# A change to a kernel

A Trainium2 kernel in raw Bass. Each change is traced through the code before it is run; then its result is given, and at the end why.

## The inputs

The reference program's inputs, by name, type and shape:

~~~text
x: float32 [32, 128, 128]
ctx_1024: float32 [32, 128, 128]
g_xattn: float32 [2]
g_ffn: float32 [2]
L0_xattn_w_sim: float32 [384]
L0_xattn_b_sim: float32 [1]
L0_xattn_W_qv: float32 [512, 128]
L0_xattn_b_qv: float32 [128]
L0_ffn_gate_weight: float32 [64, 128]
L0_ffn_e_bias: float32 [64]
L0_ffn_w1: float32 [64, 64, 128]
L0_ffn_w2: float32 [64, 128, 64]
L0_ffn_w3: float32 [64, 64, 128]
L0_ffn_shared_gate: float32 [128, 128]
L0_ffn_shared_up: float32 [128, 128]
L0_ffn_shared_down: float32 [128, 128]
L1_xattn_Wq: float32 [128, 128]
L1_xattn_bq: float32 [128]
L1_xattn_Wk: float32 [128, 128]
L1_xattn_bk: float32 [128]
L1_xattn_Wv: float32 [128, 128]
L1_xattn_bv: float32 [128]
L1_xattn_Wo: float32 [128, 128]
L1_xattn_bo: float32 [128]
L1_ffn_router_w: float32 [8, 128]
L1_ffn_router_bias: float32 [8]
L1_ffn_sw1: float32 [128, 256]
L1_ffn_sw3: float32 [128, 256]
L1_ffn_sw2: float32 [256, 128]
L1_ffn_ew1: float32 [8, 128, 128]
L1_ffn_ew2: float32 [8, 128, 128]
~~~

## The kernel

This version passes the check below. Parts that the changes do not touch are left out, as marked.

~~~python
from contextlib import ExitStack
import concourse.bass as bass
from concourse import mybir
F32 = mybir.dt.float32
BF16 = mybir.dt.bfloat16
I32 = mybir.dt.int32
ALU = mybir.AluOpType
ACT = mybir.ActivationFunctionType
AX = mybir.AxisListType
P = 128
NT = 32
QT = 4
NQ = NT // QT
E0 = 64
# ... lines 15 to 17 left out
NPAIR = E0 // 2
# ... lines 19 to 21 left out
EPS = 1e-5
# ... lines 23 to 27 left out
def at(t, n=P):
    return slice(t * n, (t + 1) * n) if isinstance(t, int) else bass.ds(t * n, n)
def after(eng, sem, t, per=1):
    if isinstance(t, int) and t < 0:
        return
    eng.wait_ge(sem, t * per + per)
def hold(eng, passed):
    eng.sem_inc(passed, 1)
def pipeline(eng, count, ring, stages):
    last = max(lag for lag, _ in stages)
    first = -(-(last + ring) // ring) * ring
    turns = (count - first) // ring
    def one(s):
        for lag, step in stages:
            t = s - lag
            if 0 <= t < count:
                step(t, t % ring, t // ring)
    for s in range(first):
        one(s)
    with eng.Fori(0, turns) as i:
        for v in range(ring):
            for lag, step in stages:
                c = first + v - lag
                step(i * ring + c, c % ring, i + c // ring)
    for s in range(first + turns * ring, count + last):
        one(s)
def build(nc, A, out, dbg=None):
    ctx = ExitStack()
    with ctx:
# ... lines 57 to 59 left out
        def sem(name):
            if name not in sems:
                sems[name] = ctx.enter_context(nc.semaphore(name))
            return sems[name]
        bank = [ctx.enter_context(nc.psum_tensor(f"bank{k}", [P, 512], F32)) for k in range(8)]
        rows_dram = nc.dram_tensor("token_rows", (NT * P, ROW), F32).ap()
        acc_dram = [nc.dram_tensor(f"expert_sums{j}", (NROWS, P), F32).ap() for j in range(2)]
        x_all = sb("x_all", NT * P)
        xT_all = sb("xT_all", NT * P)
        kT_all = sb("kT_all", NT * P)
        v_all = sb("v_all", NT * P)
# ... lines 71 to 96 left out
        bk = sb("bk", 1)
# ... lines 98 to 101 left out
        wT = sb("wT", 8 * P)
        GATE, SG, SU, SD, WQ, WK, WV, WO = range(8)
# ... lines 104 to 113 left out
        arena = sb("arena", 26200)
        used = [0]
        def carve(cols, dt=F32):
            words = cols if dt in (F32, I32) else (cols + 1) // 2
            a = arena[:, used[0]:used[0] + words]
            used[0] += words
            assert used[0] <= 26200, used[0]
            return a if dt == F32 else a.bitcast(dt)
        RA = 4
        ctx_in = [carve(P) for _ in range(RA)]
        xn = [carve(P) for _ in range(RA)]
        eT = [carve(P) for _ in range(RA)]
        cT = [carve(P) for _ in range(RA)]
        cw = [carve(P) for _ in range(RA)]
        st = [carve(6) for _ in range(RA)]
        mv = [carve(2) for _ in range(RA)]
        ve = [carve(1) for _ in range(RA)]
# ... lines 131 to 148 left out
        st1 = [carve(6) for _ in range(RA)]
        mv1 = [carve(2) for _ in range(RA)]
        ve1 = [carve(1) for _ in range(RA)]
        rstd1 = [carve(1) for _ in range(RA)]
        xn1 = [carve(P) for _ in range(RA)]
        xn1T = [carve(P) for _ in range(RA)]
        end_a = used[0]
        logits = carve(NT * E0)
# ... lines 157 to 187 left out
        gidx = carve(E0, I32)
# ... lines 189 to 212 stand in the diff
        a1 = [carve(P) for _ in range(2)]
        x2 = [carve(P) for _ in range(2)]
        cst = [carve(6) for _ in range(2)]
        cmv = [carve(2) for _ in range(2)]
        cve = [carve(1) for _ in range(2)]
# ... lines 218 to 232 left out
        RD = 4
        dst = [carve(6) for _ in range(RD)]
        dmv = [carve(2) for _ in range(RD)]
        dve_ = [carve(1) for _ in range(RD)]
# ... lines 237 to 252 left out
        fh = [carve(512) for _ in range(2)]
# ... lines 254 to 261 stand in the diff
        block = ctx.enter_context(nc.Block())
        IDENT_OK, ZEROS_OK, ROWV_OK, WCOL_OK, CONSTS_OK = 2, 5, 6, 8, 31
        BQV_OK, WQV_OK, BO_OK, WO_OK, SD_OK, HEAD_OK, SW_OK = 1, 2, 3, 4, 5, 6, 8
        @block.sync
        def _(sp):
            xd = A["x"].rearrange("t p d -> p t d")
            xv = x_all[:, :].rearrange("p (t d) -> p t d", d=P)
# ... lines 269 to 274 left out
                         allow_slow_non_contiguous=True).then_inc(sem("cols_in"), 16)
            for name, dst_ in (("L1_xattn_bq", bq), ("L1_xattn_bk", bk), ("L1_xattn_bv", bv)):
                sp.dma_start(dst_[:, :], A[name].rearrange("(p c) -> p c", c=1)).then_inc(sem("cols_in"), 16)
# ... lines 278 to 281 left out
            for name, k in (("L0_ffn_shared_gate", SG), ("L0_ffn_shared_up", SU), ("L0_ffn_shared_down", SD),
                            ("L1_xattn_Wq", WQ), ("L1_xattn_Wk", WK), ("L1_xattn_Wv", WV), ("L1_xattn_Wo", WO)):
                sp.dma_start(wn[:, k, :], A[name]).then_inc(sem("wnat_in"), 16)
            sp.dma_start(rw_nat[0:E1, :], A["L1_ffn_router_w"]).then_inc(sem("wnat_in"), 16)
            sp.dma_start(xv[:, 8:NT, :], xd[:, 8:NT, :]).then_inc(sem("x_rest"), 16)
            def ctx_tile(t, u, r):
                after(sp, sem("hqT_done"), t - RA)
                sp.dma_start(ctx_in[u], A["ctx_1024"][t:t + 1, :, :].rearrange("t p d -> p (t d)") if isinstance(t, int)
                             else A["ctx_1024"][bass.ds(t, 1), :, :].rearrange("t p d -> p (t d)")
                             ).then_inc(sem(f"ctx_in{u}"), 16)
# ... lines 292 to 298 stand in the diff
                for k in range(3):
                    sp.dma_start(av[:, k * 1408:(k + 1) * 1408], zeros[:, :]).then_inc(sem("acc_zero"), 16)
            sp.dma_start(sw1[:, :], A["L1_ffn_sw1"]).then_inc(sem("w_late"), 16)
            sp.dma_start(sw3[:, :], A["L1_ffn_sw3"]).then_inc(sem("w_late"), 16)
            sp.dma_start(sw2[:, :].rearrange("p (c n) -> p c n", c=2),
                         A["L1_ffn_sw2"].rearrange("(c p) n -> p c n", p=P)).then_inc(sem("w_late"), 16)
            sp.dma_start(ew1[:, :].rearrange("p (e n) -> p e n", e=E1),
# ... lines 306 to 320 stand in the diff
            def expert_weights(t, u, r):
                after(sp, sem("w2T_psum"), t - 2)
                for w, dst_ in (("L0_ffn_w1", w1n), ("L0_ffn_w3", w3n)):
                    src = A[w].rearrange("e f d -> (e f) d")
                    sp.dma_start(dst_[u], src[at(t), :]).then_inc(sem(f"w_in{u}"), 16)
                src = A["L0_ffn_w2"]
                e2 = src[2 * t:2 * t + 2] if isinstance(t, int) else src[bass.ds(t * 2, 2)]
# ... lines 328 to 339 left out
                sp.wait_ge(sem("y_added"), 1 + ((q * E1 + E1) * QT))
# ... lines 341 to 344 left out
            if dbg:
                for k, v in dbg.items():
                    sp.dma_start(v, {"x_all": x_all, "kT_all": kT_all, "v_all": v_all, "slot_tok": slot_tok, "cnt": cnt,
# ... lines 348 to 350 left out
        def _(pool):
            k = [0]
            def link(ins):
# ... lines 354 to 359 stand in the diff
            assert k[0] == IDENT_OK
# ... lines 361 to 367 left out
            pool.wait_ge(sem("cols_in"), 16 * 4)
# ... lines 369 to 404 left out
            def a_pow(t, u, r):
                after(pool, sem("ve_done"), t, 3)
                pool.tensor_tensor(rstd[u], ve[u], half_pow[:, 0:1], ALU.pow).then_inc(sem("rstd_done"), 1)
            def a_gmax(t, u, r):
# ... lines 409 to 411 left out
            def a_bias(t, u, r):
                after(pool, sem("x1_done"), t - RA)
                if isinstance(t, int) and t == 0:
                    pool.wait_ge(sem("scaled"), BQV_OK)
                pool.tensor_tensor(xb[u], x_all[:, at(t)], bqv_row[:, :], ALU.add).then_inc(sem("xb_done"), 1)
            def a_pow1(t, u, r):
                after(pool, sem("ve1_done"), t, 3)
                pool.tensor_tensor(rstd1[u], ve1[u], half_pow[:, 0:1], ALU.pow).then_inc(sem("rstd1_done"), 1)
            def a_keep(t, u, r):
# ... lines 421 to 432 stand in the diff
                for j in range(QT):
                    c = q * (QT * E0) + j * E0
                    pool.wait_ge(sem("s_done"), q * QT + (j + 1))
                    pool.tensor_tensor(s_bf[:, bass.ds(c + E0, E0)], s_bf[:, bass.ds(c, E0)],
                                       m_bf[:, bass.ds(c, E0)], ALU.add).then_inc(sem("s_done"), 1)
            for s_ in ("acc_zero",):
                pool.wait_ge(sem(s_), 16 * 6)
            pool.wait_ge(sem("wr_out"), 16)
# ... lines 441 to 447 stand in the diff
                                            in_offset=bass.IndirectOffsetOnAxis(ap=gi[u][:, j:j + 1], axis=0)
                                            ).then_inc(sem(f"xe_in{u}"), 16)
            def scatter(t, u, r):
                after(pool, sem("ye_done"), t)
                for j in range(2):
                    after(pool, sem(f"acc_done{j}"), t - 1, 16)
                    hold(pool, sem("pool_passed"))
# ... lines 455 to 462 stand in the diff
                after(pool, sem("x2_done"), t - 2)
                pool.tensor_tensor(x2[u], a0[u], a1[u], ALU.add).then_inc(sem("x2a"), 1)
                after(pool, sem("x2a"), t)
                pool.tensor_tensor(x_all[:, at(t)], x2[u], x_all[:, at(t)], ALU.add).then_inc(sem("x2_done"), 1)
            def c_pow(t, u, r):
                after(pool, sem("cve_done"), t, 3)
                pool.tensor_tensor(crs[u], cve[u], half_pow[:, 0:1], ALU.pow).then_inc(sem("crs_done"), 1)
# ... lines 470 to 486 left out
                after(pool, sem("dve_done"), t, 3)
# ... lines 488 to 493 left out
        def _(pe):
            def T(dst_, src, n=P):
                return pe.transpose(dst_, src, ident[0:n, 0:n])
# ... lines 497 to 510 left out
            pe.wait_ge(sem("scaled"), BO_OK)
            pe.wait_ge(sem("scaled"), WQV_OK)
            def a_T(t, u, r):
# ... lines 514 to 519 left out
            def a_S(t, u, r):
# ... lines 521 to 526 left out
            def a_PT(t, u, r):
# ... lines 528 to 530 left out
            def a_HC(t, u, r):
# ... lines 532 to 536 left out
            def a_HQ(t, u, r):
# ... lines 538 to 540 left out
            def a_OUT(t, u, r):
# ... lines 542 to 548 left out
                after(pe, sem("ehT_done"), t)
# ... lines 550 to 580 stand in the diff
            pe.wait_ge(sem("x1_done"), NT)
# ... lines 582 to 587 left out
            with pe.Fori(0, NQ) as q:
                pe.wait_ge(sem("s_done"), q * QT + (QT + 1))
                pe.wait_ge(sem("key_done"), 1 + (q))
# ... lines 591 to 601 left out
                m.then_inc(sem("lists_psum"), 1)
            pe.wait_ge(sem("s_done"), NT + 1)
            pe.wait_ge(sem("key_done"), 1 + (NQ))
            pe.matmul(bank[5][:, 0:E0], ones_bf[:, :], s_bf[:, NT * E0:(NT + 1) * E0], start=True, stop=True
                      ).then_inc(sem("cnt_psum"), 1)
# ... lines 607 to 634 stand in the diff
                after(pe, sem("w2T_done"), t - 1, 2)
                T(bank[1][:, 0:P], w2n[u]).then_inc(sem("w2T_psum"), 1)
            def b_X(t, u, r):
                after(pe, sem(f"xe_in{u}"), r, 32)
                after(pe, sem("xeT_done"), t - 1)
                T(bank[2][:, 0:P], xe[u][:, 0:P])
                T(bank[2][:, P:2 * P], xe[u][:, ROW:ROW + P]).then_inc(sem("xeT_psum"), 1)
            def b_H(t, u, r):
# ... lines 643 to 649 left out
            def b_HT(t, u, r):
                after(pe, sem("hh_done"), t)
                after(pe, sem("hhT_done"), t - 1)
                T(bank[4][:, 0:P], hh[u]).then_inc(sem("hhT_psum"), 1)
            def b_Y(t, u, r):
                after(pe, sem("hhT_done"), t)
# ... lines 656 to 662 stand in the diff
                after(pe, sem("cxn_done"), t)
                after(pe, sem("cxT_done"), t - 1)
                T(bank[0][:, 0:P], cxn[u]).then_inc(sem("cxT_psum"), 1)
            def c_Q(t, u, r):
                after(pe, sem("cxT_done"), t)
                after(pe, sem("qm_done"), t - 1)
                pe.matmul(bank[1][:, 0:P], wT[:, WQ * P:(WQ + 1) * P], cxT[u], start=True, stop=True
# ... lines 670 to 709 left out
            pe.wait_ge(sem("scaled"), WO_OK)
# ... lines 711 to 733 left out
            pe.wait_ge(sem("scaled"), SW_OK)
            with pe.Fori(0, NQ) as q:
                xq = xT_all[:, bass.ds(q * 512, 512)]
                for c in range(2):
                    pe.wait_ge(sem("fh_done"), 1 + (q * 2 + c))
# ... lines 739 to 741 left out
                pe.wait_ge(sem("fh_done"), 1 + (q * 2 + 2))
                pe.wait_ge(sem("fx_done"), 1 + (q))
# ... lines 744 to 747 left out
                m.then_inc(sem("fy_psum"), 1)
            pe.wait_ge(sem("fx_done"), 1 + (NQ))
            with pe.Fori(0, NQ) as q:
                xq = xT_all[:, bass.ds(q * 512, 512)]
                def up(e):
                    if e >= 0:
                        pe.wait_ge(sem("eh_done"), 1 + (q * E1 + (e - 1) if e >= 1 else q * E1))
# ... lines 755 to 757 left out
                    pe.wait_ge(sem("eh_done"), 1 + (q * E1 + (e + 1)))
                    if e >= 1:
                        pe.wait_ge(sem("y_added"), 1 + ((q * E1 + (e - 1)) * QT))
                    else:
                        pe.wait_ge(sem("y_added"), 1 + (q * (E1 * QT)))
# ... lines 763 to 765 left out
                    m.then_inc(sem("ey_psum"), 1)
# ... lines 767 to 772 left out
        def _(act):
# ... lines 774 to 778 left out
            act.activation(wT[:, 0:E0], bank[0][:, 0:E0], ACT.Copy).then_inc(sem("wT_done"), 1)
            act.activation(wT[:, P:4 * P], bank[0][:, P:4 * P], ACT.Copy).then_inc(sem("wT_done"), 1)
            act.activation(wT[:, 4 * P:8 * P], bank[1][:, :], ACT.Copy).then_inc(sem("wT_done"), 1)
            act.activation(rwT[:, 0:E1], bank[2][:, 0:E1], ACT.Copy).then_inc(sem("wT_done"), 1)
# ... lines 783 to 788 stand in the diff
                after(act, sem("max_steps"), t, 3)
                after(act, sem("prn_done"), t - RA)
                act.activation(pr[u], bank[1][:, 0:P], ACT.Exp, bias=nb[u], accum_out=ssum[u]
                               ).then_inc(sem("pr_done"), 1)
            def a_eb(t, u, r):
                after(act, sem("ngmax_done"), t)
                after(act, sem("hc_psum"), t - RA)
                act.activation(eb[u], msim[u].broadcast_to([P, P]), ACT.Exp, bias=ngmax[u]).then_inc(sem("eb_done"), 1)
            def a_prn(t, u, r):
# ... lines 798 to 800 left out
            def a_pT(t, u, r):
# ... lines 802 to 804 left out
            def a_hq(t, u, r):
                after(act, sem("hqT_done"), t)
                after(act, sem("out_psum"), t - RA)
                act.activation(hq[u], bank[3][:, 0:P], ACT.Copy).then_inc(sem("hq_done"), 1)
            def a_x1T(t, u, r):
                after(act, sem("xn1T_psum"), t)
                after(act, sem("lg_psum"), t - RA)
                after(act, sem("xT_kept"), t - RA)
# ... lines 813 to 844 stand in the diff
                act.activation(w13T[u].rearrange("p (e k f) -> p k e f", e=2, k=2),
                               bank[0][:, 0:2 * P].rearrange("p (k e f) -> p k e f", k=2, e=2), ACT.Copy
                               ).then_inc(sem("w13T_done"), 1)
            def b_xeT(t, u, r):
                after(act, sem("xeT_psum"), t)
                after(act, sem("h_psum"), t - 2)
                act.activation(xeT[u], bank[2][:, 0:2 * P], ACT.Copy).then_inc(sem("xeT_done"), 1)
            def b_silu(t, u, r):
                after(act, sem("h_psum"), t)
                after(act, sem("hh_done"), t - 2)
                act.activation(sil[u].rearrange("p (e f) -> p e f", e=2),
                               bank[3][:, 0:2 * P].rearrange("p (e k f) -> p e k f", e=2, k=2)[:, :, 0, :], ACT.Silu
                               ).then_inc(sem("sil_done"), 1)
            def b_hhT(t, u, r):
# ... lines 859 to 865 stand in the diff
                act.activation(cxT[u], bank[0][:, 0:P], ACT.Copy).then_inc(sem("cxT_done"), 1)
# ... lines 867 to 895 left out
                    act.wait_ge(sem("fh_done"), 1 + (q * 2 + c))
# ... lines 897 to 900 left out
                    act.wait_ge(sem("ey_psum"), 1 + (q * E1 + (e - 1) if e >= 1 else q * E1))
                    act.activation(eh[e % 2], bank[5 + e % 2][:, :], ACT.Gelu).then_inc(sem("eh_done"), 1)
        @block.vector
        def _(dve):
# ... lines 905 to 914 left out
                              ).then_inc(sem("scaled"), 1)
            dve.wait_ge(sem("wqv_in"), 16)
            dve.tensor_scalar(wqv[:, :], wqv[:, :], th[:, 0:1], None, ALU.mult).then_inc(sem("scaled"), 1)
            dve.wait_ge(sem("bvo_psum"), 1)
            link(dve.tensor_tensor(bo_row[:, :], bank[3][:, 0:P], rowv[:, BO:BO + P], ALU.add))
            dve.tensor_scalar(bo_row[:, :], bo_row[:, :], th[:, 1:2], None, ALU.mult).then_inc(sem("scaled"), 1)
            dve.tensor_scalar(wT[:, WO * P:(WO + 1) * P], wT[:, WO * P:(WO + 1) * P], th[:, 1:2], None, ALU.mult
                              ).then_inc(sem("scaled"), 1)
            dve.tensor_scalar(wT[:, SD * P:(SD + 1) * P], wT[:, SD * P:(SD + 1) * P], th[:, 2:3], None, ALU.mult
                              ).then_inc(sem("scaled"), 1)
            dve.wait_ge(sem("pool_setup"), CONSTS_OK)
            link(dve.tensor_scalar(imod8[:, :], imod8[:, :], 7, None, ALU.bitwise_and))
# ... lines 927 to 944 stand in the diff
                dve.tensor_scalar(xn[u], x_all[:, at(t)], mv[u][:, 0:1], rstd[u], ALU.subtract, ALU.mult
                                  ).then_inc(sem("xn_done"), 1)
            def a_cw(t, u, r):
                dve.wait_ge(sem("eT_done"), t * 2 + 1)
                after(dve, sem("sim_psum"), t - RA)
                dve.tensor_scalar(cw[u], cT[u], wcol[:, 2:3], wcol[:, 0:1], ALU.mult, ALU.add
                                  ).then_inc(sem("cw_done"), 1)
# ... lines 952 to 959 stand in the diff
            def a_rs(t, u, r):
                after(dve, sem("pr_done"), t)
                dve.reciprocal(rs[u], ssum[u]).then_inc(sem("rs_done"), 1)
# ... lines 963 to 973 stand in the diff
            def a_eh(t, u, r):
                after(dve, sem("hq_done"), t)
                dve.tensor_tensor(ehT[u], eT[u], hq[u], ALU.mult).then_inc(sem("ehT_done"), 1)
            def a_x1(t, u, r):
# ... lines 978 to 993 stand in the diff
            link(dve.tensor_tensor(v3(sfc, E0), v3(sc, E0), eb_b, ALU.add))
# ... lines 995 to 1029 left out
                hold(dve, sem("dve_passed"))
# ... lines 1031 to 1034 left out
                hold(dve, sem("dve_passed"))
# ... lines 1036 to 1043 left out
                hold(dve, sem("dve_passed"))
# ... lines 1045 to 1047 left out
                hold(dve, sem("dve_passed"))
# ... lines 1049 to 1075 left out
                                         ).then_inc(sem("key_done"), 1)
                dve.wait_ge(sem("key_done"), 1 + (q + 1))
# ... lines 1078 to 1081 left out
                dve.wait_ge(sem("lists_psum"), 1 + (q))
# ... lines 1083 to 1100 left out
            dve.wait_ge(sem("lists_psum"), 1 + (NQ))
# ... lines 1102 to 1121 left out
            link(dve.tensor_scalar(slot_row[:, :], slot_tok[:, :], dump_row[:, 0:1], None, ALU.subtract))
            link(dve.tensor_tensor(slot_row[:, :], slot_row[:, :], filled[:, :], ALU.mult))
# ... lines 1124 to 1138 stand in the diff
                after(dve, sem("w2T_psum"), t)
                after(dve, sem("y_psum"), t - 2)
                dve.tensor_copy(w2T[u][0:F0, 0:P], bank[1][0:F0, 0:P]).then_inc(sem("w2T_done"), 1)
                dve.tensor_copy(w2T[u][F0:P, P:2 * P], bank[1][F0:P, 0:P]).then_inc(sem("w2T_done"), 1)
            def b_hh(t, u, r):
                after(dve, sem("sil_done"), t)
                after(dve, sem("hhT_psum"), t - 2)
                dve.tensor_tensor(hh[u].rearrange("p (e f) -> p e f", e=2),
                                  bank[3][:, 0:2 * P].rearrange("p (e k f) -> p e k f", e=2, k=2)[:, :, 1, :],
                                  sil[u].rearrange("p (e f) -> p e f", e=2), ALU.mult).then_inc(sem("hh_done"), 1)
            def b_gi(t, u, r):
                after(dve, sem(f"xe_in{u}"), r - 1, 32)
                dve.tensor_copy(gi[u], gidx[:, at(t, 2)]).then_inc(sem("gi_done"), 1)
# ... lines 1152 to 1158 stand in the diff
                    col = j * ROW + P + e
                    w = xe[u][:, col:col + 1] if isinstance(t, int) else xe[u][:, bass.ds(col, 1)]
# ... lines 1161 to 1171 stand in the diff
                dve.tensor_scalar(cxn[u], x_all[:, at(t)], cmv[u][:, 0:1], crs[u], ALU.subtract, ALU.mult
# ... lines 1173 to 1181 left out
            def c_max(t, u, g):
                dve.wait_ge(sem("s_psum"), t * 4 + (g + 1))
                dve.tensor_reduce(smax[u][:, g * 4:g * 4 + 4], bank[2 + g % 2][:, :].rearrange("p (h k) -> p h k", h=4),
                                  AX.X, ALU.max).then_inc(sem("smax_done"), 1)
# ... lines 1186 to 1199 left out
            def c_x3(t, u, r):
                after(dve, sem("c_out_psum"), t)
# ... lines 1202 to 1208 stand in the diff
            ])
# ... lines 1210 to 1225 stand in the diff
            dve.wait_ge(sem("dsc_done"), 1)
            link(dve.tensor_tensor(selv[:, :, 0:8], v3(dsc, E1),
                                   rowv[:, RB:RB + E1].rearrange("p (a e) -> p a e", a=1).broadcast_to([P, NT, E1]),
                                   ALU.add))
# ... lines 1230 to 1248 left out
            with dve.Fori(0, NQ) as q:
                for c in range(2):
                    dve.wait_ge(sem("fg_done"), q * 2 + (c + 1))
                    dve.wait_ge(sem("fy_psum"), 1 + (q))
                    dve.tensor_tensor(fh[c], bank[3][:, :], fg[c], ALU.mult).then_inc(sem("fh_done"), 1)
                dve.wait_ge(sem("fy_psum"), 1 + (q + 1))
                xq = x_all[:, bass.ds(q * 512, 512)]
                dve.tensor_tensor(xq, bank[4][:, :], xq, ALU.add).then_inc(sem("fx_done"), 1)
            dve.wait_ge(sem("fx_done"), 1 + (NQ))
            with dve.Fori(0, NQ) as q:
                for e in range(E1):
                    dve.wait_ge(sem("ey_psum"), 1 + (q * E1 + (e + 1)))
                    dve.wait_ge(sem("y_added"), 1 + ((q * E1 + e) * QT))
# ... lines 1262 to 1265 left out
                                                 op0=ALU.mult, op1=ALU.add).then_inc(sem("y_added"), 1)
# ... lines 1267 to 1286 left out
~~~

## The check

Each version is built for the chip and then run in the instruction-level simulator with its race detector on. The run must end, and the outputs must be finite and agree with the reference within bounds. A version can fail by a data race, a semaphore race, a deadlock, NaN or inf, wrong values, a read of memory that it has not written, or a refusal by the build. The simulator fills memory that was never written with NaN and refuses most reads of bytes that still belong to an earlier tile.

## Change 1, to the kernel above

~~~diff
--- before.py
+++ after.py
@@ -189,24 +189,21 @@
         sidx = carve(E0, I32)
         end_r = used[0]
         used[0] = 0
-        RB_ = 2
-        w1n = [carve(P) for _ in range(RB_)]
-        w3n = [carve(P) for _ in range(RB_)]
-        w2n = [carve(P) for _ in range(RB_)]
-        w13T = [carve(2 * P) for _ in range(RB_)]
-        w2T = [carve(2 * P) for _ in range(RB_)]
+        RB_ = 4
+        w1n = [carve(P) for _ in range(2)] * 2
+        w3n = [carve(P) for _ in range(2)] * 2
+        w2n = [carve(P) for _ in range(2)] * 2
+        w13T = [carve(2 * P) for _ in range(2)] * 2
+        w2T = [carve(2 * P) for _ in range(2)] * 2
         xe = [carve(2 * ROW) for _ in range(RB_)]
-        xeT = [carve(2 * P) for _ in range(RB_)]
-        sil = [carve(P) for _ in range(RB_)]
-        hh = [carve(P) for _ in range(RB_)]
-        hhT = [carve(P) for _ in range(RB_)]
+        xeT = [carve(2 * P) for _ in range(2)] * 2
+        sil = [carve(P) for _ in range(2)] * 2
+        hh = [carve(P) for _ in range(2)] * 2
+        hhT = [carve(P) for _ in range(2)] * 2
         ye = [carve(2 * P) for _ in range(RB_)]
         gi = [carve(2, I32) for _ in range(RB_)]
         si = [carve(2, I32) for _ in range(RB_)]
-        kv_in = [carve(P) for _ in range(2)]
-        kv_T = [carve(P) for _ in range(2)]
-        sh_s = [carve(512) for _ in range(2)]
-        sh_h = [carve(512) for _ in range(2)]
+        sh_s, sh_u, sh_h, sh_y = (carve(512) for _ in range(4))
         assert used[0] <= end_a
         used[0] = end_a
         a0 = [carve(P) for _ in range(2)]
@@ -254,8 +251,8 @@
         fg = [carve(512) for _ in range(2)]
         eh = [carve(512) for _ in range(2)]
         assert used[0] <= end_a
-        FREE_AT_START = dict(pe=("lists_psum", "ey_psum", "fy_psum"), act=("eh_done",),
-                             dve=("key_done", "shh_done", "shx_done", "fh_done", "fx_done", "y_added"))
+        FREE_AT_START = dict(pe=("lists_psum", "ey_psum", "fy_psum"), act=("eh_done", "shu_done", "shy_done"),
+                             pool=("shh_done", "shx_done"), dve=("key_done", "fh_done", "fx_done", "y_added"))
         def start(eng, name):
             for n in FREE_AT_START[name]:
                 eng.sem_inc(sem(n), 1)
@@ -292,7 +289,7 @@
             def rows_out(t, u, r):
                 after(sp, sem("xn1_done"), t)
                 sp.dma_start(rows_dram[at(t), 0:P], xn1[u]).then_inc(sem(f"rows_out{u}"), 16)
-            pipeline(sp, NT, RA, [(0, ctx_tile), (3, rows_out)])
+            pipeline(sp, NT, RA, [(0, ctx_tile), (4, rows_out)])
             sp.wait_ge(sem("pool_setup"), ZEROS_OK)
             for acc in acc_dram:
                 av = acc.rearrange("(p r) d -> p (r d)", p=P)
@@ -306,15 +303,9 @@
                          A["L1_ffn_ew1"].rearrange("e p n -> p e n")).then_inc(sem("w_late"), 16)
             sp.dma_start(ew2[:, :].rearrange("p (e n) -> p e n", e=E1),
                          A["L1_ffn_ew2"].rearrange("e p n -> p e n")).then_inc(sem("w_late"), 16)
-            def kv_tile(t, u, r):
-                after(sp, sem("kvT"), t - 2)
-                sp.dma_start(kv_in[u], A["ctx_1024"][t:t + 1, :, :].rearrange("t p d -> p (t d)") if isinstance(t, int)
-                             else A["ctx_1024"][bass.ds(t, 1), :, :].rearrange("t p d -> p (t d)")
-                             ).then_inc(sem(f"ctx_in{u}"), 16)
             sp.wait_ge(sem("lg_done"), NT)
             for u in range(RA):
                 sp.wait_ge(sem(f"rows_out{u}"), 16 * (NT // RA))
-            pipeline(sp, NT, 2, [(0, kv_tile)])
             sp.wait_ge(sem("wr_done"), 1)
             sp.dma_start(rows_dram[:, P:ROW].rearrange("(t p) e -> p t e", p=P),
                          wr.rearrange("p (t e) -> p t e", e=E0)).then_inc(sem("wr_out"), 16)
@@ -354,6 +345,7 @@
                 k[0] += 1
                 ins.then_inc(sem("pool_setup"), 1)
                 pool.wait_ge(sem("pool_setup"), k[0])
+            start(pool, "pool")
             link(pool.memset(ident[:, :], 0.0))
             link(pool.affine_select(out=ident[:, :], in_=ident[:, :], compare_op=ALU.not_equal, fill=1.0, base=0,
                                pattern=[[-1, P]], channel_multiplier=1))
@@ -421,12 +413,18 @@
                 after(pool, sem("xn1T_done"), t)
                 pool.tensor_copy(xT_all[:, at(t)], xn1T[u]).then_inc(sem("xT_kept"), 1)
             pool.wait_ge(sem("x_rest"), 16)
-            pipeline(pool, NT, RA, [(0, a_pow), (1, a_gmax), (2, a_pow1), (1, a_bias), (3, a_keep)])
+            pipeline(pool, NT, RA, [(2, a_gmax), (4, a_pow1), (3, a_bias), (5, a_keep), (0, a_pow)])
             pool.wait_ge(sem("lg_done"), NT)
             pool.wait_ge(sem("xn1T_psum"), NT)
             pool.wait_ge(sem("out_psum"), NT)
             for u in range(2):
                 pool.memset(w2T[u], 0.0).then_inc(sem("w2T_zero"), 1)
+            with pool.Fori(0, NQ) as q:
+                pool.wait_ge(sem("shu_done"), 1 + (q + 1))
+                pool.tensor_tensor(sh_h, sh_s, sh_u, ALU.mult).then_inc(sem("shh_done"), 1)
+                pool.wait_ge(sem("shy_done"), 1 + (q + 1))
+                xq = x_all[:, bass.ds(q * 512, 512)]
+                pool.tensor_tensor(xq, xq, sh_y, ALU.add).then_inc(sem("shx_done"), 1)
             pool.memset(s_bf[:, 0:E0], 0.0).then_inc(sem("s_done"), 1)
             with pool.Fori(0, NQ) as q:
                 pool.wait_ge(sem("m_done"), q + 1)
@@ -441,7 +439,7 @@
             pool.wait_ge(sem("idx_done"), 2)
             def gather(t, u, r):
                 after(pool, sem("gi_done"), t)
-                after(pool, sem("ye_done"), t - 2)
+                after(pool, sem("ye_done"), t - RB_)
                 for j in range(2):
                     hold(pool, sem("pool_passed"))
                     pool.indirect_dma_start(out=xe[u][:, j * ROW:(j + 1) * ROW], out_offset=None, in_=rows_dram,
@@ -455,8 +453,7 @@
                     pool.indirect_dma_start(out=acc_dram[j], out_offset=bass.IndirectOffsetOnAxis(ap=si[u][:, j:j + 1], axis=0),
                                             in_=ye[u][:, j * P:(j + 1) * P], in_offset=None, compute_op=ALU.add,
                                             bounds_check=NROWS - 1, oob_is_err=True).then_inc(sem(f"acc_done{j}"), 16)
-            pipeline(pool, NPAIR, 2, [(2, scatter), (0, gather)])
-            pool.wait_ge(sem("k_done"), NT)
+            pipeline(pool, NPAIR, RB_, [(3, scatter), (0, gather)])
             pool.wait_ge(sem("v_done"), NT)
             def c_sum(t, u, r):
                 after(pool, sem(f"sums_in{u}"), r, 32)
@@ -550,31 +547,37 @@
                 pe.matmul(b, ehT[u], wqv[:, 2 * P:3 * P], start=False, stop=True).then_inc(sem("out_psum"), 1)
             def a_XT(t, u, r):
                 after(pe, sem("xn1_done"), t)
-                after(pe, sem("xn1T_done"), t - 1)
+                after(pe, sem("lg_done"), t - 1)
                 T(bank[6][:, 0:P], xn1[u]).then_inc(sem("xn1T_psum"), 1)
             def a_LG(t, u, r):
                 after(pe, sem("xn1T_done"), t)
-                after(pe, sem("lg_done"), t - 1)
-                pe.matmul(bank[7][:, 0:P], xn1T[u], wT[:, GATE * P:(GATE + 1) * P], start=True, stop=True
+                pe.matmul(bank[6][:, P:2 * P], xn1T[u], wT[:, GATE * P:(GATE + 1) * P], start=True, stop=True
                           ).then_inc(sem("lg_psum"), 1)
-            pipeline(pe, NT, RA, [(0, a_T), (2, a_OUT), (1, a_PT), (1, a_HC), (3, a_XT), (0, a_S), (1, a_HQ),
-                                  (3, a_LG)])
+            def a_KV(t, u, r):
+                after(pe, sem("v_done"), t - 1)
+                b = bank[7]
+                pe.matmul(b[:, 0:P], wT[:, WK * P:(WK + 1) * P], cT[u], start=True, stop=True)
+                pe.matmul(b[:, P:2 * P], cT[u], wT[:, WV * P:(WV + 1) * P], start=True, stop=True
+                          ).then_inc(sem("kv_psum"), 1)
+            pipeline(pe, NT, RA, [(2, a_S), (4, a_OUT), (3, a_PT), (1, a_T), (5, a_XT), (3, a_HC), (3, a_HQ),
+                                  (2, a_KV), (5, a_LG)])
+            pe.wait_ge(sem("xT_kept"), NT)
             pe.wait_ge(sem("eT_done"), 2 * NT)
             pe.wait_ge(sem("pr_done"), NT)
             pe.wait_ge(sem("pT_done"), NT)
-            def kv_T_(t, u, r):
-                pe.wait_ge(sem(f"ctx_in{u}"), 16 * (NT // RA) + r * 16 + 16)
-                after(pe, sem("kvT_done"), t - 1)
-                T(bank[0][:, 0:P], kv_in[u]).then_inc(sem("kvT"), 1)
-            def kv_K(t, u, r):
-                after(pe, sem("kvT_done"), t)
-                after(pe, sem("k_done"), t - 1)
-                pe.matmul(bank[1][:, 0:P], wT[:, WK * P:(WK + 1) * P], kv_T[u], start=True, stop=True
-                          ).then_inc(sem("k_psum"), 1)
-                after(pe, sem("v_done"), t - 1)
-                pe.matmul(bank[2][:, 0:P], kv_T[u], wT[:, WV * P:(WV + 1) * P], start=True, stop=True
-                          ).then_inc(sem("v_psum"), 1)
-            pipeline(pe, NT, 2, [(0, kv_T_), (1, kv_K)])
+            pe.wait_ge(sem("scaled"), SD_OK)
+            with pe.Fori(0, NQ) as q:
+                xq = xT_all[:, bass.ds(q * 512, 512)]
+                pe.wait_ge(sem("shu_done"), 1 + q)
+                pe.matmul(bank[0][:, :], wT[:, SG * P:(SG + 1) * P], xq, start=True, stop=True)
+                pe.matmul(bank[1][:, :], wT[:, SU * P:(SU + 1) * P], xq, start=True, stop=True
+                          ).then_inc(sem("sh_psum"), 1)
+                pe.wait_ge(sem("shh_done"), 1 + (q + 1))
+                pe.wait_ge(sem("shy_done"), 1 + q)
+                for j in range(QT):
+                    m = pe.matmul(bank[2][:, j * P:(j + 1) * P], sh_h[:, j * P:(j + 1) * P],
+                                  wT[:, SD * P:(SD + 1) * P], start=True, stop=True)
+                m.then_inc(sem("shy_psum"), 1)
             pe.wait_ge(sem("pool_setup"), CONSTS_OK)
             pe.wait_ge(sem("lg_done"), NT)
             pe.wait_ge(sem("xn1T_done"), NT)
@@ -607,28 +610,10 @@
             pe.wait_ge(sem("tbl_done"), 1)
             pe.wait_ge(sem("hq_done"), NT)
             pe.matmul(bank[3][:, :], same8[:, :], tbl[2][:, :], start=True, stop=True).then_inc(sem("slot_psum"), 1)
-            pe.wait_ge(sem("xT_kept"), NT)
-            pe.wait_ge(sem("k_done"), NT)
-            pe.wait_ge(sem("v_done"), NT)
-            pe.wait_ge(sem("kvT_done"), NT)
-            with pe.Fori(0, NQ // 2) as i:
-                for u in range(2):
-                    q = i * 2 + u
-                    xq = xT_all[:, bass.ds(q * 512, 512)]
-                    pe.wait_ge(sem("shh_done"), 1 + (q))
-                    pe.matmul(bank[0][:, :], wT[:, SG * P:(SG + 1) * P], xq, start=True, stop=True)
-                    pe.matmul(bank[1][:, :], wT[:, SU * P:(SU + 1) * P], xq, start=True, stop=True
-                              ).then_inc(sem("sh_psum"), 1)
-                    pe.wait_ge(sem("shh_done"), 1 + (q + 1))
-                    pe.wait_ge(sem("shx_done"), 1 + (q))
-                    for j in range(QT):
-                        m = pe.matmul(bank[2][:, j * P:(j + 1) * P], sh_h[u][:, j * P:(j + 1) * P],
-                                      wT[:, SD * P:(SD + 1) * P], start=True, stop=True)
-                    m.then_inc(sem("shy_psum"), 1)
-            pe.wait_ge(sem("shx_done"), 1 + (NQ))
+            pe.wait_ge(sem("shy_done"), 1 + NQ)
             pe.wait_ge(sem("slot_done"), 1)
             def b_W(t, u, r):
-                after(pe, sem(f"w_in{u}"), r, 48)
+                after(pe, sem(f"w_in{u % 2}"), r * 2 + u // 2, 48)
                 after(pe, sem("w13T_done"), t - 1)
                 T(bank[0][:, 0:P], w1n[u])
                 T(bank[0][:, P:2 * P], w3n[u]).then_inc(sem("w13T_psum"), 1)
@@ -656,7 +641,7 @@
                 after(pe, sem("w2T_done"), t, 2)
                 after(pe, sem("ye_done"), t - 1)
                 pe.matmul(bank[5][:, 0:2 * P], hhT[u], w2T[u], start=True, stop=True).then_inc(sem("y_psum"), 1)
-            pipeline(pe, NPAIR, 2, [(0, b_W), (0, b_X), (0, b_H), (1, b_HT), (1, b_Y)])
+            pipeline(pe, NPAIR, RB_, [(0, b_W), (1, b_X), (2, b_HT), (1, b_H), (2, b_Y)])
             pe.wait_ge(sem("ye_done"), NPAIR)
             pe.wait_ge(sem("w2T_done"), 2 * NPAIR)
             def c_XT(t, u, r):
@@ -783,6 +768,7 @@
             def a_E(t, u, r):
                 after(act, sem("T_psum"), t)
                 after(act, sem("out_psum"), t - RA)
+                after(act, sem("kv_psum"), t - RA)
                 act.activation(cT[u], bank[0][:, P:2 * P], ACT.Copy).then_inc(sem("eT_done"), 1)
                 act.activation(eT[u], bank[0][:, 0:P], ACT.Copy).then_inc(sem("eT_done"), 1)
             def a_exp(t, u, r):
@@ -813,32 +799,24 @@
                 act.activation(xn1T[u], bank[6][:, 0:P], ACT.Copy).then_inc(sem("xn1T_done"), 1)
             def a_lg(t, u, r):
                 after(act, sem("lg_psum"), t)
-                act.activation(logits[:, at(t, E0)], bank[7][:, 0:E0], ACT.Copy).then_inc(sem("lg_done"), 1)
-            pipeline(act, NT, RA, [(1, a_eb), (0, a_E), (1, a_pT), (3, a_x1T), (0, a_exp), (1, a_hq), (0, a_prn),
-                                   (3, a_lg)])
+                act.activation(logits[:, at(t, E0)], bank[6][:, P:P + E0], ACT.Copy).then_inc(sem("lg_done"), 1)
+            def a_kv(t, u, r):
+                after(act, sem("kv_psum"), t)
+                act.activation(kT_all[:, at(t)], bank[7][:, 0:P], ACT.Identity, bias=bk[:, 0:1])
+                act.activation(v_all[:, at(t)], bank[7][:, P:2 * P], ACT.Copy).then_inc(sem("v_done"), 1)
+            act.wait_ge(sem("cols_in"), 16 * 4)
+            pipeline(act, NT, RA, [(3, a_eb), (2, a_exp), (3, a_pT), (1, a_E), (5, a_x1T), (3, a_hq), (2, a_prn),
+                                   (2, a_kv), (5, a_lg)])
             act.wait_ge(sem("lg_done"), NT)
             act.activation(sc, logits, ACT.Sigmoid).then_inc(sem("sc_done"), 1)
-            act.wait_ge(sem("lg_psum"), NT)
-            act.wait_ge(sem("xT_kept"), NT)
-            act.wait_ge(sem("out_psum"), NT)
-            def kv_t(t, u, r):
-                after(act, sem("kvT"), t)
-                after(act, sem("v_psum"), t - 2)
-                act.activation(kv_T[u], bank[0][:, 0:P], ACT.Copy).then_inc(sem("kvT_done"), 1)
-            def kv_e(t, u, r):
-                after(act, sem("k_psum"), t)
-                act.activation(kT_all[:, at(t)], bank[1][:, 0:P], ACT.Identity, bias=bk[:, 0:1]
-                               ).then_inc(sem("k_done"), 1)
-                after(act, sem("v_psum"), t)
-                act.activation(v_all[:, at(t)], bank[2][:, 0:P], ACT.Copy).then_inc(sem("v_done"), 1)
-            act.wait_ge(sem("cols_in"), 16 * 4)
-            pipeline(act, NT, 2, [(0, kv_t), (1, kv_e)])
-            with act.Fori(0, NQ // 2) as i:
-                for u in range(2):
-                    q = i * 2 + u
-                    act.wait_ge(sem("sh_psum"), q + 1)
-                    act.wait_ge(sem("shh_done"), 1 + (q))
-                    act.activation(sh_s[u], bank[0][:, :], ACT.Silu).then_inc(sem("shs_done"), 1)
+            with act.Fori(0, NQ) as q:
+                act.wait_ge(sem("sh_psum"), q + 1)
+                act.wait_ge(sem("shh_done"), 1 + q)
+                act.activation(sh_s, bank[0][:, :], ACT.Silu)
+                act.activation(sh_u, bank[1][:, :], ACT.Copy).then_inc(sem("shu_done"), 1)
+                act.wait_ge(sem("shy_psum"), q + 1)
+                act.wait_ge(sem("shx_done"), 1 + q)
+                act.activation(sh_y, bank[2][:, :], ACT.Copy).then_inc(sem("shy_done"), 1)
             def b_w13(t, u, r):
                 after(act, sem("w13T_psum"), t)
                 after(act, sem("h_psum"), t - 2)
@@ -859,7 +837,7 @@
                 after(act, sem("hhT_psum"), t)
                 after(act, sem("y_psum"), t - 2)
                 act.activation(hhT[u], bank[4][:, 0:P], ACT.Copy).then_inc(sem("hhT_done"), 1)
-            pipeline(act, NPAIR, 2, [(0, b_w13), (0, b_xeT), (0, b_silu), (1, b_hhT)])
+            pipeline(act, NPAIR, RB_, [(0, b_w13), (1, b_xeT), (2, b_hhT), (1, b_silu)])
             def c_xT(t, u, r):
                 after(act, sem("cxT_psum"), t)
                 after(act, sem("q_psum"), t - 2)
@@ -927,18 +905,24 @@
             link(dve.tensor_scalar(mod8[:, :], imod8[:, :], 0, None, ALU.is_equal))
             link(dve.tensor_scalar(ihead[:, :], ihead[:, :], 3, 3, ALU.logical_shift_right, ALU.bitwise_and))
             dve.tensor_scalar(head_m[:, :], ihead[:, :], 0, None, ALU.is_equal).then_inc(sem("scaled"), 1)
-            def norm_stats(src, s_, m_, v_, stats, t):
-                hold(dve, sem("dve_passed"))
-                dve.bn_stats(s_, src).then_inc(stats, 1)
-                dve.wait_ge(stats, t * 3 + 1)
-                hold(dve, sem("dve_passed"))
-                dve.bn_aggr(m_, s_).then_inc(stats, 1)
-                dve.wait_ge(stats, t * 3 + 2)
-                dve.tensor_scalar(v_, m_[:, 1:2], EPS, None, ALU.add).then_inc(stats, 1)
-            def a_stats(t, u, r):
+            def norm_steps(src, s_, m_, v_, stats, first=None):
+                def sums(t, u, r):
+                    if first:
+                        first(t, u, r)
+                    hold(dve, sem("dve_passed"))
+                    dve.bn_stats(s_[u], src[:, at(t)]).then_inc(sem(stats), 1)
+                def moments(t, u, r):
+                    dve.wait_ge(sem(stats), t * 3 + 1)
+                    hold(dve, sem("dve_passed"))
+                    dve.bn_aggr(m_[u], s_[u]).then_inc(sem(stats), 1)
+                def variance(t, u, r):
+                    dve.wait_ge(sem(stats), t * 3 + 2)
+                    dve.tensor_scalar(v_[u], m_[u][:, 1:2], EPS, None, ALU.add).then_inc(sem(stats), 1)
+                return sums, moments, variance
+            def x_there(t, u, r):
                 if isinstance(t, int) and t in (0, 8):
                     dve.wait_ge(sem("x_first" if t == 0 else "x_rest"), 16)
-                norm_stats(x_all[:, at(t)], st[u], mv[u], ve[u], sem("ve_done"), t)
+            a_sums, a_moments, a_var = norm_steps(x_all, st, mv, ve, "ve_done", x_there)
             def a_xn(t, u, r):
                 after(dve, sem("rstd_done"), t)
                 after(dve, sem("hc_psum"), t - RA)
@@ -952,8 +936,10 @@
             def a_max(t, u, r):
                 after(dve, sem("sim_psum"), t)
                 dve.tensor_reduce(mraw[u], bank[1][:, 0:P], AX.X, ALU.max).then_inc(sem("max_steps"), 1)
+            def a_msim(t, u, r):
                 dve.wait_ge(sem("max_steps"), t * 3 + 1)
                 dve.tensor_scalar(msim[u], mraw[u], rowv[:, BSIM:BSIM + 1], None, ALU.add).then_inc(sem("max_steps"), 1)
+            def a_nb(t, u, r):
                 dve.wait_ge(sem("max_steps"), t * 3 + 2)
                 dve.tensor_scalar(nb[u], msim[u], -1.0, rowv[:, BSIM:BSIM + 1], ALU.mult, ALU.add
                                   ).then_inc(sem("max_steps"), 1)
@@ -963,11 +949,13 @@
             def a_ng(t, u, r):
                 after(dve, sem("gmax_done"), t)
                 dve.tensor_scalar(ngmax[u], gmax[u], -1.0, None, ALU.mult).then_inc(sem("ngmax_done"), 1)
-            def a_hc(t, u, r):
+            def a_hcr(t, u, r):
                 after(dve, sem("hc_psum"), t)
                 dve.reciprocal(hcr[u], bank[4][:, P:P + 1]).then_inc(sem("hc_steps"), 1)
+            def a_hc(t, u, r):
                 dve.wait_ge(sem("hc_steps"), t * 3 + 1)
                 dve.tensor_scalar(hc[u], bank[4][:, 0:1], hcr[u], None, ALU.mult).then_inc(sem("hc_steps"), 1)
+            def a_ec(t, u, r):
                 dve.wait_ge(sem("hc_steps"), t * 3 + 2)
                 after(dve, sem("out_psum"), t - RA)
                 dve.tensor_scalar(ecT[u], eT[u], hc[u], None, ALU.mult).then_inc(sem("hc_steps"), 1)
@@ -978,16 +966,19 @@
                 after(dve, sem("out_psum"), t)
                 after(dve, sem("xb_done"), t)
                 dve.tensor_tensor(x_all[:, at(t)], bank[5][:, 0:P], xb[u], ALU.add).then_inc(sem("x1_done"), 1)
+            def x1_there(t, u, r):
                 after(dve, sem("x1_done"), t)
-                norm_stats(x_all[:, at(t)], st1[u], mv1[u], ve1[u], sem("ve1_done"), t)
+            b_sums, b_moments, b_var = norm_steps(x_all, st1, mv1, ve1, "ve1_done", x1_there)
             def a_xn1(t, u, r):
                 after(dve, sem("rstd1_done"), t)
                 after(dve, sem("xn1T_psum"), t - RA)
                 after(dve, sem(f"rows_out{u}"), r - 1, 16)
                 dve.tensor_scalar(xn1[u], x_all[:, at(t)], mv1[u][:, 0:1], rstd1[u], ALU.subtract, ALU.mult
                                   ).then_inc(sem("xn1_done"), 1)
-            pipeline(dve, NT, RA, [(0, a_stats), (1, a_ng), (0, a_xn), (2, a_x1), (1, a_hc), (0, a_cw), (2, a_xn1),
-                                   (0, a_max), (0, a_rs), (1, a_eh)])
+            pipeline(dve, NT, RA, [
+                (3, a_ng), (1, a_xn), (2, a_max), (4, a_x1), (2, a_msim), (4, b_sums), (2, a_nb), (4, b_moments),
+                (1, a_cw), (4, b_var), (0, a_sums), (3, a_hcr), (2, a_rs), (0, a_moments), (3, a_hc), (4, a_xn1),
+                (0, a_var), (3, a_ec), (3, a_eh)])
             dve.wait_ge(sem("sc_done"), 1)
             v3 = lambda b, n: b.rearrange("p (t e) -> p t e", e=n)
             eb_b = rowv[:, EB:EB + E0].rearrange("p (a e) -> p a e", a=1).broadcast_to([P, NT, E0])
@@ -1124,15 +1115,6 @@
             link(dve.tensor_scalar(slot_row[:, :], slot_row[:, :], dump_row[:, 0:1], None, ALU.add))
             dve.tensor_copy(sidx[:, :], slot_row[:, :]).then_inc(sem("idx_done"), 1)
             dve.tensor_copy(rsum[:, 1:2], cnt[:, 0:1]).then_inc(sem("slot_done"), 1)
-            dve.wait_ge(sem("scaled"), SD_OK)
-            with dve.Fori(0, NQ // 2) as i:
-                for u in range(2):
-                    q = i * 2 + u
-                    dve.wait_ge(sem("shs_done"), q + 1)
-                    dve.tensor_tensor(sh_h[u], bank[1][:, :], sh_s[u], ALU.mult).then_inc(sem("shh_done"), 1)
-                    dve.wait_ge(sem("shy_psum"), q + 1)
-                    xq = x_all[:, bass.ds(q * 512, 512)]
-                    dve.tensor_tensor(xq, bank[2][:, :], xq, ALU.add).then_inc(sem("shx_done"), 1)
             def b_w2(t, u, r):
                 if isinstance(t, int) and t < 2:
                     dve.wait_ge(sem("w2T_zero"), 2)
@@ -1152,7 +1134,7 @@
             def b_y(t, u, r):
                 after(dve, sem("y_psum"), t)
                 for j in range(2):
-                    after(dve, sem(f"acc_done{j}"), t - 2, 16)
+                    after(dve, sem(f"acc_done{j}"), t - RB_, 16)
                 dve.tensor_copy(si[u], sidx[:, at(t, 2)])
                 for j in range(2):
                     e = 2 * t + j if isinstance(t, int) else t * 2 + j
@@ -1161,11 +1143,11 @@
                     m = dve.tensor_scalar(ye[u][:, j * P:(j + 1) * P], bank[5][:, j * P:(j + 1) * P], w, None, ALU.mult)
                 m.then_inc(sem("ye_done"), 1)
             dve.wait_ge(sem("idx_done"), 2)
-            pipeline(dve, NPAIR, 2, [(0, b_gi), (1, b_w2), (2, b_y), (1, b_hh)])
+            pipeline(dve, NPAIR, RB_, [(0, b_gi), (0, b_w2), (1, b_hh), (2, b_y)])
             dve.wait_ge(sem("scaled"), HEAD_OK)
-            def c_stats(t, u, r):
+            def x2_there(t, u, r):
                 after(dve, sem("x2_done"), t)
-                norm_stats(x_all[:, at(t)], cst[u], cmv[u], cve[u], sem("cve_done"), t)
+            c_sums, c_moments, c_var = norm_steps(x_all, cst, cmv, cve, "cve_done", x2_there)
             def c_xn(t, u, r):
                 after(dve, sem("crs_done"), t)
                 after(dve, sem("cxT_psum"), t - 2)
@@ -1202,7 +1184,8 @@
                 after(dve, sem("x2b_done"), t)
                 dve.tensor_tensor(x_all[:, at(t)], bank[7][:, 0:P], x2b[u], ALU.add).then_inc(sem("x3_done"), 1)
             pipeline(dve, NT, 2, [
-                (1, lambda t, u, r: c_max(t, u, 0)), (1, lambda t, u, r: c_max(t, u, 1)), (0, c_stats),
+                (1, lambda t, u, r: c_max(t, u, 0)), (1, lambda t, u, r: c_max(t, u, 1)),
+                (0, c_sums), (0, c_moments), (0, c_var),
                 (1, lambda t, u, r: c_dif(t, u, 0)), (1, lambda t, u, r: c_dif(t, u, 1)), (0, c_xn),
                 (1, lambda t, u, r: c_max(t, u, 2)), (2, c_o), (1, lambda t, u, r: c_dif(t, u, 2)), (2, c_o2),
                 (1, lambda t, u, r: c_max(t, u, 3)), (0, c_qm), (1, lambda t, u, r: c_dif(t, u, 3)), (2, c_x3),
@@ -1210,16 +1193,16 @@
             dve.wait_ge(sem("w_late"), 16 * 5)
             dve.tensor_scalar(sw2[:, :], sw2[:, :], th[:, 3:4], None, ALU.mult).then_inc(sem("scaled"), 1)
             dve.tensor_scalar(ew2[:, :], ew2[:, :], th[:, 3:4], None, ALU.mult).then_inc(sem("scaled"), 1)
-            def d_stats(t, u, r):
+            def x3_there(t, u, r):
                 if isinstance(t, int) and t == 0:
                     dve.wait_ge(sem("x3_done"), NT)
-                norm_stats(x_all[:, at(t)], dst[u], dmv[u], dve_[u], sem("dve_done"), t)
+            d_sums, d_moments, d_var = norm_steps(x_all, dst, dmv, dve_, "dve_done", x3_there)
             def d_xn(t, u, r):
                 after(dve, sem("drs_done"), t)
                 after(dve, sem("dxT_psum"), t - RD)
                 dve.tensor_scalar(dxn[u], x_all[:, at(t)], dmv[u][:, 0:1], drs[u], ALU.subtract, ALU.mult
                                   ).then_inc(sem("dxn_done"), 1)
-            pipeline(dve, NT, RD, [(0, d_stats), (1, d_xn)])
+            pipeline(dve, NT, RD, [(0, d_sums), (2, d_xn), (0, d_moments), (1, d_var)])
             selv, s8v_, s8xv, slv = v3(selx, 14), v3(s8, 8), v3(s8x, 8), v3(sleft, 14)
             link(dve.memset(selx, BIG))
             link(dve.memset(s8x, BIG))
~~~

### Trace

1. Diff inventory, in order.
- Arena: `RB_` becomes 4. `xe`, `ye`, `gi`, `si` get four slots, the others two slots listed twice. `kv_in`/`kv_T` go, and single `sh_s, sh_u, sh_h, sh_y` are added.
- Seeds: `shu_done`, `shy_done` (act), `shh_done`, `shx_done` (pool).
- sp: `rows_out` lag 4, the kv tile loads are removed.
- pool: new lags; the shared FFN multiply and x_all add move here; gather/scatter use ring 4.
- PE: bank 6 shared by XT and LG; `a_KV` uses bank 7; the shared FFN moves ahead of routing; `b_*` use ring 4.
- act: `a_kv`, copies of banks 0, 1, 2.
- dve: norm steps are split, the shared FFN is removed, expert steps use ring 4.

2. Seeds. PE waits `shu_done` at 1+q; act's seed gives 1, so q=0 passes. After act's copy it is 2. Pool waits 1+(q+1)=2. Act waits `shh_done` 1+q; the seed is 1. Each of the four has a single incrementing engine. The last trip, q=7: PE waits `shu_done` 8, later `shh_done` 9, and after the loop `shy_done` 9. All are reached.

3. Shared FFN order. PE fills banks 0 and 1, act reads both, pool makes `sh_h`, PE fills bank 2, act makes `sh_y`, pool adds. Bank 0 is rewritten only after `shu_done`, bank 2 only after `shy_done` 1+q, and `sh_y` only after `shx_done` 1+q. Pool touches only SBUF, so its operands are legal. `sh_s` has no increment, but the next act instruction has one; the Trainium skill's PSUM page calls the ScalarE queue strict FIFO and puts completion on the instruction that carries the increment. `shu_done` therefore follows both writes.

4. Banks 6 and 7. XT(t) waits `lg_done` t-1, so act has read both halves of bank 6. LG(t) waits `xn1T_done` t, so the first half is no longer being read. KV(t) waits `v_done` t-1. Does KV wait for cT(t)? Dve's `a_cw` waits `eT_done` t*2+1; PE's `a_S`, issued just before KV, should wait `cw_done`, but its lines are left out. In reverse, `after(act, sem("kv_psum"), t - RA)` protects cT.

5. Phase-a deadlock at step s=10. Dve starts with ng(7), which needs gmax(7), done by pool in step 9. xn(9) needs pow(9), last in pool's step 9, after var(9). PE S(8) needs cw(8) from dve step 9. OUT(6) needs ehT(6) from dve step 9. HC(7) needs eb(7), act's first item, fed by ng(7). Dve xn1(6) waits for pow1(6), which needs b_var(6), earlier in the same dve list. No cycle shows in the printed waits.

6. Ring-4 expert phase. For t=6, u=2, r=1: `b_W` waits `w_in0` for index 1*2+1=3, so 48*4, which is the fourth load on slot 0 (t=0,2,4,6). t=31: u=3, r=7, index 15, the sixteenth load on `w_in1`. Gather(t) waits `ye_done` t-4, and b_y waits `acc_done` t-4, matching four slots. The doubled lists have waits at distance 2 or tighter (`h_psum` t-2, `y_psum` t-2). These close.

7. Which waits left with the kv block? Formerly sp did `sp.wait_ge(sem(f"rows_out{u}"), 16 * (NT // RA))`, then loaded `kv_in`. PE waited on those loads before `kvT`, act followed, PE waited `k_done`/`v_done`, and only then ran the shared FFN. So every `sh_*` write came after the last `rows_out` completion. Now the loads are gone and sp's wait leads only to `wr_out`, which pool awaits after the FFN loop. Do the `sh_*` bytes coincide with `xn1`?

8. Words of the new layout, with ROW = P + E0 = 192 from the `rows_dram` column split. w1n, w3n, w2n: 768. w13T, w2T: 1792. xe 4*384: 3328. xeT: 3840. sil, hh, hhT: 4608. ye 4*256: 5632. gi, si: 5648. Then sh_s 5648-6160, sh_u 6160-6672, sh_h 6672-7184, sh_y 7184-7696.

9. Phase a: ctx_in to cw 2560, st, mv, ve to 2596. Lines 131 to 148 are left out, eighteen lines. The ring buffers used elsewhere and not printed are rstd, mraw, msim, nb, ssum, rs, gmax, ngmax, hcr, hc (4 words each) and pr, prn, pT, eb, ecT, hq, ehT, xb (512 each). If each has one line, that is eighteen names and 4136 words, giving 6732. st1, mv1, ve1, rstd1 reach 6772; xn1 is 6772-7284, xn1T 7284-7796, and end_a is 7796. The assert 7696 <= 7796 holds. Independently of the inferred sizes, the assert requires end_a >= 7696, and avoiding xn1 would need end_a >= 8720, 924 words more than those lines appear to hold.

10. So sh_h covers xn1[0], xn1[1], xn1[2] and 28 words of xn1[3]; sh_y covers the rest of xn1[3] and much of xn1T. Readers of xn1: PE's XT, and sp's DMA `sp.dma_start(rows_dram[at(t), 0:P], xn1[u])`. Completion of the DMAs for t=28..31 takes each `rows_out{u}` to 128. Dve's `after(dve, sem(f"rows_out{u}"), r - 1, 16)` at r=7 waits only for 112, that is, tiles up to 27. Nothing else but sp waits for 128.

11. What precedes pool's first write `pool.tensor_tensor(sh_h, sh_s, sh_u, ALU.mult)`? Pool waits `lg_done`, `xn1T_psum`, `out_psum` at NT, then `shu_done` 2. That hangs on PE's waits for `xT_kept`, `eT_done`, `pr_done`, `pT_done` and `scaled`, and on act's waits. None comes from `rows_out` 28..31. Both the DMA of tile 31 and the XT chain start from `xn1_done` 32 and run independently. The DMA page puts a transfer's fixed cost at about 2 µs, and its completion semaphore shows it has ended. The DMA read of xn1 and pool's write of sh_h are unordered. Late bytes would also corrupt the token rows.

12. Other early overlays. `w2T` memset covers 1280-1792, i.e. eT[2..3] and cT[0..1]. KV(31) was issued before LG(31) on PE, and `lg_done` NT covers it. sh_s lies over late phase-a buffers, whose dve and PE readers precede `lg_done` NT. x_all: dve's last reads precede `xn1_done`, hence `xn1T_psum` NT, which pool awaits. These hold.

13. Weighing. The counts, banks and rings hold where printed. The fault met first should be the unordered pair: sp's `rows_out` DMA reads of xn1 for the last four tiles against pool's write of `sh_h` at q=0, with act's `sh_y` write into xn1[3] next. It depends on the omitted carve sizes, which name count and assert both support. The forecast is a data race.

Verdict before the run: it fails with a data race (chance of passing: 15 in 100).

### Result

The version failed with a data race.

~~~text
RaceCondition: Single-core race (core 0)
WRITE(arena) without proper synchronization with prior op READ(arena) that updates rows_out0 to 128, but this WRITE only waited on rows_out0 >= 112. The prior op is SDMA packets on HWDGE queue of SP (qSPDynamicHW) engines 0,1,2,3,4,5,6,7,8,9,10,11,12,13,14,15 (#82 on engine 0).
Prior Instruction I-177 :  SP DMACopy wait:S[xn1_done]>=29 out=[dt.float32@token_rows_set+688128:[[192, 128], [1, 128]]] in=[dt.float32@arena_set+6772:[[26200, 128], [1, 128]]] queue=qSPDynamicHW mode=Copy oob_is_err=True cce_op=AluOpType.bypass single_packet=False ant_dge_precooked=True  update:S[rows_out0]+=16
Current Instruction I-697 :  PL TensorTensor wait:S[shu_done]>=R[Pool_tmp_694] out=[dt.float32@arena_set+6672:[[26200, 128], [1, 512]]] in=[dt.float32@arena_set+5648:[[26200, 128], [1, 512]], dt.float32@arena_set+6160:[[26200, 128], [1, 512]]] op=AluOpType.mult  update:S[shh_done]++1
~~~

## Trying a fix

Steps 10 and 11 found it. I-177 is slot 0's `rows_out` read of `xn1`, bringing `rows_out0` to 128; I-697 is pool's `sh_h` write at 6672, covered only to 112. Pool must await all four final counts before its FFN loop; `sh_y` then follows through `shh_done` and `shy_psum`.

~~~diff
--- before.py
+++ after.py
@@ -420,4 +420,6 @@
             for u in range(2):
                 pool.memset(w2T[u], 0.0).then_inc(sem("w2T_zero"), 1)
+            for u in range(RA):
+                pool.wait_ge(sem(f"rows_out{u}"), 16 * (NT // RA))
             with pool.Fori(0, NQ) as q:
                 pool.wait_ge(sem("shu_done"), 1 + (q + 1))
~~~

Each `rows_out{u}` receives eight increments of 16, so 128 is its final count and no later increment can race. Those DMAs need only `xn1_done` and sp's earlier steps, none of which needs pool's FFN loop, so no deadlock is added. All four `xn1` slots are then free before `sh_h` and `sh_y` are written. The remaining risk is a fault hidden in the later ring-4 expert steps or left-out bank choices; the printed waits there appear to close. Chance of passing: 80 in 100.

The patched version deadlocked.

~~~text
DeadlockException: Deadlock detected!
simulate(): machine quiescent with 26 timeline(s) still parked — deadlock:
  core 0 I-1238: parked on SemWait { wait: SyncWait { sync_type: semaphore, id: 170, ant_name: Some("dve_done"), wait_mode: sem_ge_imm, wait_value: Some(6), wait_reg: None }, receive_overhead_ns: 35 }
  core 0 I-1240: parked on DeviceAcquire { device: Engine { engine: Pool, component: WAIT_STAGE }, role: OTHER, parts: DeviceParts { mask: 65535, mode: 0 } }
  core 0 I-1242: parked on DeviceAcquire { device: Engine { engine: Pool, component: WAIT_STAGE }, role: OTHER, parts: DeviceParts { mask: 65535, mode: 0 } }
  core 0 I-1244: parked on DeviceAcquire { device: Engine { engine: Pool, component: WAIT_STAGE }, role: OTHER, parts: DeviceParts { mask: 65535, mode: 0 } }
[cut]
~~~

### A second try, on top of the first

The reported race is gone, and a second fault that it hid now shows. The printed part, cut after four of 26 timelines, has I-1238 waiting for `dve_done` 6, the `after(pool, sem("dve_done"), t, 3)` count for t=1. In the changed `pipeline(dve, NT, RD, ...)`, step 0 runs `d_sums(0)` and `d_moments(0)`, giving 2. Step 1 runs `d_sums(1)`, giving 3, then `d_moments(1)` waits for 1*3+1=4. The missing increment is `d_var(0)`, which stands after it at lag 1, so dve blocks itself. Count 3 also admits pool's tile 0 before `dve_[0]` is written. A repair must issue `d_var(t)` before `d_sums(t+1)`; lag 0 does so. The a, b and c norm triples already keep one lag each, in order.

~~~diff
--- before.py
+++ after.py
@@ -1205,5 +1205,5 @@
                 dve.tensor_scalar(dxn[u], x_all[:, at(t)], dmv[u][:, 0:1], drs[u], ALU.subtract, ALU.mult
                                   ).then_inc(sem("dxn_done"), 1)
-            pipeline(dve, NT, RD, [(0, d_sums), (2, d_xn), (0, d_moments), (1, d_var)])
+            pipeline(dve, NT, RD, [(0, d_sums), (2, d_xn), (0, d_moments), (0, d_var)])
             selv, s8v_, s8xv, slv = v3(selx, 14), v3(s8, 8), v3(s8x, 8), v3(sleft, 14)
             link(dve.memset(selx, BIG))
~~~

Increments now run 3t+1, 3t+2, 3t+3 in tile order, so both dve waits and pool's wait name the right instruction. `d_xn` keeps lag 2, still before `d_moments(t+4)` and `d_var(t+4)` reuse its ring slot, so four slots suffice. Pool's left-out phase-d stages could still conflict with that lag, and the final router and expert code has not yet been exercised in this version, though the change leaves its printed lines alone. Chance of passing: 88 in 100.

The patched version passed the check.

The race is gone and phase d completes; the version was not run on a chip. The patch cures both faults. It gives up pool's overlap with the last `rows_out` transfers and `d_var`'s one-step lag; `d_xn` keeps lag 2. "Pool must await all four final counts" is too strict: the order is required, and a wait that PE makes before its shared FFN would also supply it. "A repair must issue `d_var(t)` before `d_sums(t+1)`" is also too strict: it holds while the three steps share `dve_done` and the waits on it keep their values. With a semaphore for each step, and each wait moved to the semaphore of the step it needs, `d_var` could keep lag 1. The `d_var` hunk was not tested alone.

## Why change 1 failed

Only the full completion count shows that a DMA is done; the Trainium skill's DMA page says so, and the first message applies it. In the passing kernel sp waited for 128, then loaded `kv_in`; PE waited for those loads before `kvT`, then for `k_done`, before the shared FFN. The overlap itself is older: the former `sh_h[1]` lay at words 6408 to 6920, over `xn1[0]`, and that chain kept it safe. A chip has no order here either and could write wrong token rows; not run there.

The second run adds a rule. A semaphore shared by several steps of one engine counts increments, not steps. A wait for `t * 3 + 1` means the right instruction only if all three increments of the earlier tile come first in program order, and the increment that an in-order engine awaits may not stand later in its own program order.

The trace in hindsight. The forecast was right. Steps 7 to 11 decided it, and step 10 named both the pair and 112 against 128. Step 9 guessed the omitted carves; the message confirms `xn1` at 6772, and `sh_h` at 6672 confirms step 8.

These statements are false. Step 4 says that `a_S` is "issued just before KV": in PE's list `a_S` comes first and six stages stand between them. It still comes earlier in the same pipeline step for the same tile, so the argument keeps its order. Step 13: "The counts, banks and rings hold where printed". The `dve_done` counts of the printed `d_` pipeline do not hold, and no step of the trace checked them. Step 7: "sp's wait leads only to `wr_out`". The `w_in` loads issued later by sp also follow it, and PE awaits them in `b_W`; that comes after the shared FFN, so the finding stands.

Step 4 left `a_S` waiting on `cw_done` to omitted lines, and step 12 placed the readers under `sh_s` partly on them. The patched version keeps those parts, so the simulator raises no objection there. The first message named only the race; the deadlock showed once that was mended, and the patched version passed with `d_var` at lag 0.

To carry over. When a block is removed or moved ahead in a kernel that overlays arenas, list the DMA completion waits that it carried, and check that the first new write over a DMA's source still follows the last full count, since ring reuse waits leave the last round uncovered. When steps that share one counting semaphore get different lags, recount its increments in program order for the first two tiles.
